# A change to a kernel

A Trainium2 kernel in raw Bass for eight cores. Each change is traced through the code before it is run; then its result is given, and at the end why.

## The inputs

From the reference program:

~~~python
kernel_name = 'mk_seq_preln_d1_jaxref_1024_4841b5'
def setup_inputs(seed: int = 0):
    np.random.seed(seed)
    _w = jnp.asarray
    def _L0_attn_setup():
        import jax, jax.numpy as jnp
        import numpy as np
        B, N, DIM = (4, 8192, 1024)
        H, DH, W = (16, 64, 128)
        INNER = H * DH
        key = jax.random.key(seed)
        k0, k1, k2, k3 = jax.random.split(key, 4)
        s = 0.02
        return {'x': jax.random.normal(k0, (B, N, DIM), jnp.float32), 'wq': jax.random.normal(k1, (DIM, INNER), jnp.float32) * s, 'wkv': jax.random.normal(k2, (DIM, 2 * INNER), jnp.float32) * s, 'wo': jax.random.normal(k3, (INNER, DIM), jnp.float32) * s, 'bo': jnp.zeros((DIM,), jnp.float32)}
    _L0_attn_in = _L0_attn_setup()
    def _L0_ffn_setup():
        import jax, jax.numpy as jnp
        import numpy as np
        BLOCK = 16
        _GRID = jnp.array([0.0, 0.5, 1.0, 1.5, 2.0, 3.0, 4.0, 6.0], dtype=jnp.float32)
        _MID = jnp.array([0.25, 0.75, 1.25, 1.75, 2.5, 3.5, 5.0], dtype=jnp.float32)
        def fp4_quant_dequant(x):
            shape = x.shape
            xb = x.reshape(shape[:-1] + (shape[-1] // BLOCK, BLOCK))
            scale = jnp.max(jnp.abs(xb), axis=-1, keepdims=True) / 6.0
            scale = jnp.maximum(scale, jnp.float32(1e-12))
            xn = xb / scale
            idx = jnp.searchsorted(_MID, jnp.abs(xn))
            q = _GRID[idx] * jnp.sign(xn) * scale
            return q.reshape(shape)
        def fp4_linear(x, w):
            xq = fp4_quant_dequant(x)
            wq = fp4_quant_dequant(w)
            return jnp.einsum('bsk,nk->bsn', xq, wq)
        key = jax.random.key(seed)
        k1, k2, k3, k4 = jax.random.split(key, 4)
        H, I = (1024, 2816)
        x = jax.random.normal(k1, (4, 4096, H), dtype=jnp.float32)
        w_gate = jax.random.normal(k2, (I, H), dtype=jnp.float32) * 0.02
        w_up = jax.random.normal(k3, (I, H), dtype=jnp.float32) * 0.02
        w_down = jax.random.normal(k4, (H, I), dtype=jnp.float32) * 0.02
        return {'x': x, 'w_gate': w_gate, 'w_up': w_up, 'w_down': w_down}
    _L0_ffn_in = _L0_ffn_setup()
    _d = {
        "L0_attn_x": _L0_attn_in["x"],
        "L0_attn_wq": _L0_attn_in["wq"],
        "L0_attn_wkv": _L0_attn_in["wkv"],
        "L0_attn_wo": _L0_attn_in["wo"],
        "L0_attn_bo": _L0_attn_in["bo"],
        "L0_ffn_w_gate": _L0_ffn_in["w_gate"],
        "L0_ffn_w_up": _L0_ffn_in["w_up"],
        "L0_ffn_w_down": _L0_ffn_in["w_down"],
    }
    _x0 = _d["L0_attn_x"]
    _d["L0_attn_x"] = jax.random.normal(jax.random.fold_in(jax.random.key(seed), 1), (32, 2048, 1024), dtype=_x0.dtype)
    del _x0
    return _d
~~~

## The kernel

This version passes the check below.

~~~python
import numpy as np
import ml_dtypes
from contextlib import ExitStack
import concourse.bass as bass
import concourse.mybir as mybir
from concourse.bass_utils import run_bass_kernel_spmd
F32 = mybir.dt.float32
BF16 = mybir.dt.bfloat16
AF = mybir.ActivationFunctionType
ALU = mybir.AluOpType
AX = mybir.AxisListType
NCORES = 8
SEQ = 2048
DM = 1024
H = 16
W = 128
FI = 2816
CHUNK = 512
PAIRS = H // 2
CPS = SEQ // CHUNK
A_WQ = 0
A_WK = 8192
A_WV = 16384
A_WO = 24576
A_XNT = 32768
A_QZ = A_XNT + 2 * 4096
A_KR = A_QZ + 2 * 512
A_VR = A_KR + 8 * 1024
VSLOTS = 9
A_VZ = A_VR + VSLOTS * 1040
A_P = A_VZ + 1040
A_PT = A_P + 4 * 1024
A_AO = A_PT + 4 * 1024
A_AOT = A_AO + 4 * 256
A_XN = A_AOT + 2 * 4096
A_JNK = A_XN + 2 * 1024
A_R = A_JNK + 1024
A_WOUT = A_R + 2 * 512
A_ZK = A_WOUT + 2 * 512
A_END = A_ZK + 128
WGQ = 0
WUQ = 22528
WDQ = 45056
F_XQT = 67584
F_XQ = F_XQT + 3 * 1024
F_HQ = F_XQ + 1024
F_HQT = F_HQ + 2 * FI
F_R = F_HQT + 2 * FI
F_END = F_R + 2 * 512
NBF = max(A_END, F_END)
Q_V = 0
Q_W = 1024
Q_S = 2048
Q_AM = 3072
Q_SC = Q_AM + 128
Q_RC = Q_SC + 256
LN = Q_RC + 128
NM = LN + 64
RS = NM + 16
EXPO = RS + 8
OV = EXPO + 8
B_XL = OV
B_XR = B_XL + 2 * 1024
B_WX = B_XR + 2 * 1024
B_BO = B_WX + 2 * 512
G_SG = OV
G_H = G_SG + 1024
G_HX = G_H + 1024
G_X1 = G_HX + 1024
G_XR = G_X1 + 2 * 1024
NF32 = max(B_BO + 1024, G_XR + 2 * 1024)
PS_D = 0
PS_AV = 1024
PS_S = 2048
LO_C = 1.15 * 4194304.0
SQ_K = float(np.sqrt(0.18 * 4194304.0))
SHRINK = -(1.0 - 2.0 ** -21)
SLICES = [(j * 512, min(512, FI - j * 512)) for j in range((FI + 511) // 512)]
NS = len(SLICES)
DOWN_K = [0, 0, 6, 6, 5, 5]
ENGS = ("sync", "scalar", "vector", "tensor", "gpsimd")
class Sem:
    def __init__(self, nc, es, name):
        self.h = es.enter_context(nc.semaphore(name))
        self.name = name
        self.n = 0
    def take(self, k=1):
        self.n += k
        return self.n
class Prog:
    def __init__(self, nc):
        self.nc = nc
        self.streams = {e: [] for e in ENGS}
    def on(self, eng, fn):
        self.streams[eng].append(fn)
    def emit(self):
        with self.nc.Block() as b:
            for eng, part in (("sync", b.sync), ("scalar", b.scalar), ("vector", b.vector),
                              ("tensor", b.tensor), ("gpsimd", b.gpsimd)):
                fns = self.streams[eng]
                part(lambda e, fns=fns: [f(e) for f in fns])
class Line:
    def __init__(self, prog, eng, sem, inline):
        self.prog, self.eng, self.sem, self.inline = prog, eng, sem, inline
        self.passed = {}
    def step(self, fn, after=()):
        n = self.sem.take(1)
        need = self.fresh(after)
        sem, inline = self.sem, self.inline
        def run(e):
            held = need[-1:] if inline else []
            for s, k in need[:len(need) - len(held)]:
                e.wait_ge(s.h, k)
            ins = fn(e)
            for s, k in held:
                ins.wait_op(s.h, k, "sem-ge")
            ins.then_inc(sem.h, 1)
        self.prog.on(self.eng, run)
        return (sem, n)
    def dma(self, fn, slot, after=()):
        n = slot.take(16)
        need = self.fresh(after)
        def run(e):
            for s, k in need:
                e.wait_ge(s.h, k)
            fn(e).then_inc(slot.h, 16)
        self.prog.on(self.eng, run)
        return (slot, n)
    def hold(self, after):
        need = self.fresh(after)
        self.prog.on(self.eng, lambda e: [e.wait_ge(s.h, k) for s, k in need])
    def fresh(self, after):
        need = []
        for tok in after:
            if tok is not None and self.passed.get(tok[0].name, 0) < tok[1]:
                self.passed[tok[0].name] = tok[1]
                need.append(tok)
        return need
class Core:
    def __init__(self, nc, es):
        self.nc, self.es = nc, es
        self.prog = Prog(nc)
        self.pe = Line(self.prog, "tensor", Sem(nc, es, "s_pe"), False)
        self.act = Line(self.prog, "scalar", Sem(nc, es, "s_act"), True)
        self.dve = Line(self.prog, "vector", Sem(nc, es, "s_dve"), True)
        self.pool = Line(self.prog, "gpsimd", Sem(nc, es, "s_pool"), False)
        self.sp = Line(self.prog, "sync", Sem(nc, es, "s_sp"), False)
        self.lines = (self.pe, self.act, self.dve, self.pool, self.sp)
        self.slots = []
        self.bfar = es.enter_context(nc.sbuf_tensor("bfar", [128, NBF], BF16))
        self.far = es.enter_context(nc.sbuf_tensor("far", [128, NF32], F32))
        self.ps = es.enter_context(nc.psum_tensor("ps", [128, 4096], F32))
        self.mask = es.enter_context(nc.sbuf_tensor("mask_sb", [W, W], BF16))
        self.ident = es.enter_context(nc.sbuf_tensor("ident_sb", [W, W], BF16))
    def ring(self, name, n):
        made = [Sem(self.nc, self.es, f"{name}{i}") for i in range(n)]
        self.slots += made
        return made
    def b(self, off, dims, part=0, np_=128):
        return bass.AP(self.bfar, part * NBF + off, [[NBF, np_]] + dims)
    def f(self, off, dims):
        return bass.AP(self.far, off, [[NF32, 128]] + dims)
    def p(self, col, dims, part=0, np_=128):
        return bass.AP(self.ps, part * 4096 + col, [[4096, np_]] + dims)
    def fence(self):
        tokens = [(ln.sem, ln.sem.n) for ln in self.lines if ln.sem.n]
        tokens += [(s, s.n) for s in self.slots if s.n]
        for ln in self.lines:
            ln.hold(tokens)
class Quant:
    def __init__(self, core, r_off):
        self.c, self.r_off = core, r_off
        self.sq, self.v, self.r = {}, {}, {}
        self.tmp = {}
    def amax(self, g, src, nw, after):
        c, nb = self.c, nw // 16
        self.tmp[g] = c.dve.step(lambda e: e.tensor_reduce(
            out=c.f(Q_AM + (g % 3) * 32, [[1, nb], [1, 1]]), in_=src,
            axis=AX.X, op=ALU.max, apply_absolute_value=True), after)
    def scale(self, g, nw):
        c, nb = self.c, nw // 16
        self.tmp[g] = c.dve.step(lambda e: e.tensor_scalar(
            out=c.f(Q_SC + (g % 3) * 32, [[1, nb]]), in0=c.f(Q_AM + (g % 3) * 32, [[1, nb]]),
            scalar1=1.0 / 6.0, scalar2=1e-12, op0=ALU.mult, op1=ALU.max), [self.tmp[g]])
    def recip(self, g, nw):
        c, nb = self.c, nw // 16
        self.tmp[g] = c.dve.step(lambda e: e.reciprocal(
            out=c.f(Q_RC + (g % 3) * 32, [[1, nb]]),
            in_=c.f(Q_SC + (g % 3) * 32, [[1, nb]])), [self.tmp[g]])
    def ratio(self, g, src, nw):
        c, nb = self.c, nw // 16
        self.v[g] = c.dve.step(lambda e: e.scalar_tensor_tensor(
            out=c.f(Q_V + (g % 2) * 512, [[16, nb], [1, 16]]), in0=src, scalar=SHRINK,
            in1=c.f(Q_RC + (g % 3) * 32, [[1, nb], [0, 16]]),
            op0=ALU.mult, op1=ALU.mult), [self.sq.get(g - 2), self.tmp[g]])
    def square(self, g, nw):
        c = self.c
        self.sq[g] = c.act.step(lambda e: e.activation(
            out=c.f(Q_W + (g % 2) * 512, [[1, nw]]), in_=c.f(Q_V + (g % 2) * 512, [[1, nw]]),
            func=AF.Square, scale=SQ_K), [self.r.get(g - 2), self.v[g]])
    def shift(self, g, nw):
        c = self.c
        self.tmp[g] = c.dve.step(lambda e: e.scalar_tensor_tensor(
            out=c.f(Q_S, [[1, nw]]), in0=c.f(Q_W + (g % 2) * 512, [[1, nw]]), scalar=LO_C,
            in1=c.f(Q_V + (g % 2) * 512, [[1, nw]]), op0=ALU.add, op1=ALU.add),
            [self.r.get(g - 1), self.sq[g]])
    def round(self, g, nw):
        c = self.c
        self.r[g] = c.dve.step(lambda e: e.scalar_tensor_tensor(
            out=c.b(self.r_off + (g % 2) * 512, [[1, nw]]),
            in0=c.f(Q_W + (g % 2) * 512, [[1, nw]]), scalar=LO_C, in1=c.f(Q_S, [[1, nw]]),
            op0=ALU.add, op1=ALU.subtract), [self.tmp[g]])
    def put(self, g, dst, nw, after):
        c, nb = self.c, nw // 16
        return c.dve.step(lambda e: e.tensor_tensor(
            out=dst, in0=c.b(self.r_off + (g % 2) * 512, [[16, nb], [1, 16]]),
            in1=c.f(Q_SC + (g % 3) * 32, [[1, nb], [0, 16]]), op=ALU.mult),
            list(after) + [self.r[g]])
def ln_scalars(c, base, col, n, stats):
    def col8(i):
        return c.f(base + i * 8 + col, [[1, n]])
    sm, ssq, rstd, bias, nm, t1, ve = (col8(i) for i in range(7))
    half = c.f(EXPO, [[1, n]])
    tok = c.pool.step(lambda e: e.tensor_scalar(
        out=nm, in0=sm, scalar1=-1.0 / DM, scalar2=None, op0=ALU.mult), stats)
    tok = c.pool.step(lambda e: e.tensor_tensor(out=t1, in0=nm, in1=nm, op=ALU.mult), [tok])
    tok2 = c.pool.step(lambda e: e.tensor_scalar(
        out=ve, in0=ssq, scalar1=1.0 / DM, scalar2=None, op0=ALU.mult), [])
    tok = c.pool.step(lambda e: e.tensor_tensor(out=ve, in0=ve, in1=t1, op=ALU.subtract),
                      [tok, tok2])
    tok = c.pool.step(lambda e: e.tensor_scalar(
        out=ve, in0=ve, scalar1=0.0, scalar2=1e-5, op0=ALU.max, op1=ALU.add), [tok])
    tok = c.pool.step(lambda e: e.tensor_tensor(out=rstd, in0=ve, in1=half, op=ALU.pow), [tok])
    tok = c.pool.step(lambda e: e.tensor_tensor(out=t1, in0=rstd, in1=rstd, op=ALU.mult), [tok])
    tok = c.pool.step(lambda e: e.tensor_tensor(out=t1, in0=t1, in1=ve, op=ALU.mult), [tok])
    tok = c.pool.step(lambda e: e.tensor_scalar(
        out=t1, in0=t1, scalar1=-0.5, scalar2=1.5, op0=ALU.mult, op1=ALU.add), [tok])
    tok = c.pool.step(lambda e: e.tensor_tensor(out=rstd, in0=rstd, in1=t1, op=ALU.mult), [tok])
    return c.pool.step(lambda e: e.tensor_tensor(out=bias, in0=nm, in1=rstd, op=ALU.mult),
                       [tok])
def attention(c, d, n_tok):
    pe, act, dve, pool, sp = c.pe, c.act, c.dve, c.pool, c.sp
    n_chunks = n_tok // CHUNK
    n_units = n_chunks * PAIRS
    n_tiles = n_tok // 128
    s_wv = c.ring("a_wv", 2)
    s_wk = c.ring("a_wk", 4)
    s_wq = c.ring("a_wq", 4)
    s_c = c.ring("a_c", 4)
    s_x = c.ring("a_x", 4)
    s_xr = c.ring("a_xr", 2)
    s_xnt = c.ring("a_xnt", 2)
    s_pt = c.ring("a_pt", 4)
    s_aot = c.ring("a_aot", 4)
    s_x1 = c.ring("a_x1", 2)
    s_wx = c.ring("a_wx", 2)
    s_wout = c.ring("a_wout", 2)
    t_x, t_xn, t_xnt, t_stat, t_lnp = {}, {}, {}, {}, {}
    t_k, t_qe, t_ke, t_ve = {}, {}, {}, {}
    t_sim, t_max, t_exp, t_pt, t_av, t_norm, t_aot = {}, {}, {}, {}, {}, {}, {}
    t_xr, t_xb, t_res, t_x1, t_wo = {}, {}, {}, {}, {}
    def xl(T, at=0):
        base = B_XR + (T - 2) * DM if T in (2, 3) else B_XL + (T % 2) * DM
        return c.f(base, [[1, DM]])
    def load_x(T):
        sem = s_x[T] if T in (2, 3) else s_x[T % 2]
        free = t_xn.get(T - 4 if T in (4, 5) else T - 2) if T >= 4 else None
        t_x[T] = sp.dma(lambda e: e.dma_start(
            out=xl(T), in_=d["x"][T * 128:(T + 1) * 128, :]), sem, [free])
    def load_w(off, src, col0, ncol, pitch, sem):
        return pool.dma(lambda e: e.dma_start(
            out=c.b(off, [[DM, 8], [1, ncol]]),
            in_=bass.AP(src.tensor, col0, [[pitch, 128], [pitch * 128, 8], [1, ncol]])), sem)
    def load_wv(h):
        return load_w(A_WV + h * 512, d["wkv"], DM + h * 512, 512, 2 * DM, s_wv[h])
    def load_wk(i):
        return load_w(A_WK + i * 256, d["wkv"], i * 256, 256, 2 * DM, s_wk[i])
    def load_wq(i):
        return load_w(A_WQ + i * 256, d["wq"], i * 256, 256, DM, s_wq[i])
    t_wv, t_wk, t_wq = {}, {}, {}
    for T in range(4):
        load_x(T)
    t_mask = sp.dma(lambda e: e.dma_start(out=c.mask[:], in_=d["mask"]), s_c[0])
    t_ident = sp.dma(lambda e: e.dma_start(out=c.ident[:], in_=d["ident"]), s_c[1])
    t_wv[0] = load_wv(0)
    for i in range(2):
        t_wk[i] = load_wk(i)
        t_wq[i] = load_wq(i)
    t_wv[1] = load_wv(1)
    for i in range(2, 4):
        t_wk[i] = load_wk(i)
        t_wq[i] = load_wq(i)
    t_bo = pool.dma(lambda e: e.dma_start(
        out=c.f(B_BO, [[1, DM]]), in_=bass.AP(d["bo"].tensor, 0, [[0, 128], [1, DM]])), s_c[2])
    t_wo_w = load_w(A_WO, d["wo"], 0, DM, DM, s_c[3])
    for off, size in ((A_ZK, 128), (A_VZ, 1040)):
        t_zero = dve.step(lambda e, off=off, size=size: e.memset(c.b(off, [[1, size]]), 0.0))
    t_half = dve.step(lambda e: e.memset(c.f(EXPO, [[1, 8]]), -0.5))
    t_const = dve.step(lambda e: e.memset(
        c.b(A_VR + 64, [[65, (VSLOTS + 1) * 16], [1, 1]]), 1.0), [t_zero])
    pool.hold([t_half])
    def square_sum(T):
        col = T % 4
        t_stat[T] = act.step(lambda e: e.activation(
            out=c.b(A_JNK, [[1, DM]]), in_=xl(T), func=AF.Square,
            accum_out=c.f(LN + 8 + col, [[1, 1]])),
            [t_lnp.get(T - 4), t_stat.get(T - 1), t_x[T]])
    def plain_sum(T):
        col = T % 4
        t_stat[T] = act.step(lambda e: e.activation(
            out=c.b(A_JNK, [[1, DM]]), in_=xl(T), func=AF.Copy,
            accum_out=c.f(LN + col, [[1, 1]])), [t_stat[T]])
    def scalars(T):
        tok = ln_scalars(c, LN, T % 4, 2, [t_xn.get(T - 4), t_xn.get(T - 3), t_stat[T], t_stat[T + 1]])
        t_lnp[T] = t_lnp[T + 1] = tok
    def normalize(T):
        sl, col = T % 2, T % 4
        t_xn[T] = act.step(lambda e: e.activation(
            out=c.b(A_XN + sl * DM, [[1, DM]]), in_=xl(T),
            func=AF.Identity, bias=c.f(LN + 24 + col, [[1, 1]]),
            scale=c.f(LN + 16 + col, [[1, 1]])), [t_xnt.get(T - 2), t_lnp[T]])
    def turn_x(T):
        cc, t = T // 4, T % 4
        t_xnt[T] = sp.dma(lambda e: e.dma_start_transpose(
            out=c.b(A_XNT + (cc % 2) * 4096 + t * 128, [[512, 8], [1, 128]]),
            in_=c.b(A_XN + (T % 2) * DM, [[1, DM]])), s_xnt[T % 2],
            [t_k.get((cc - 2) * 8 + 7), t_xn[T]])
    def turn_x_pe(T):
        t, col = T % 4, PS_S + (T % 2) * 1024
        def fn(e):
            for k in range(8):
                ins = e.matmul(c.p(col + k * 128, [[1, 128]]),
                               c.b(A_XN + (T % 2) * DM + k * 128, [[1, 128]]), c.ident[:],
                               start=True, stop=True)
            return ins
        tok = pe.step(fn, [t_ident, t_xnt.get(T - 2), t_xn[T]])
        t_xnt[T] = dve.step(lambda e: e.tensor_copy(
            out=c.b(A_XNT + t * 128, [[512, 8], [1, 128]]),
            in_=c.p(col, [[128, 8], [1, 128]])), [tok])
    bank_free = [None, None]
    count = [0]
    def group(lhs, rhs, after):
        bank = count[0] % 2
        count[0] += 1
        col = PS_D + bank * 512
        def fn(e):
            for k in range(8):
                ins = e.matmul(c.p(col, [[1, 512]]), lhs(k), rhs(k),
                               start=(k == 0), stop=(k == 7))
            return ins
        return bank, col, pe.step(fn, list(after) + [bank_free[bank]])
    def xnt_tokens(cc):
        return [t_xnt[cc * 4 + t] for t in range(4)]
    def proj_q(n):
        cc, p = n // 8, n % 8
        xo = A_XNT + (cc % 2) * 4096
        bank, col, tok = group(lambda k: c.b(A_WQ + k * DM + p * 128, [[1, 128]]),
                               lambda k: c.b(xo + k * 512, [[1, 512]]),
                               [t_wq[p // 2]] + xnt_tokens(cc))
        return lambda: evac_q(n, bank, col, tok)
    def evac_q(n, bank, col, tok):
        t_qe[n] = bank_free[bank] = act.step(lambda e: e.activation(
            out=c.b(A_QZ + (n % 2) * 512, [[1, 512]]), in_=c.p(col, [[1, 512]]),
            func=AF.Copy, scale=0.125), [t_sim.get((n - 2, 1)), tok])
    def proj_k(n):
        cc, p = n // 8, n % 8
        xo = A_XNT + (cc % 2) * 4096
        bank, col, tok = group(lambda k: c.b(A_WK + k * DM + p * 128, [[1, 128]]),
                               lambda k: c.b(xo + k * 512, [[1, 512]]),
                               [t_wk[p // 2]] + xnt_tokens(cc))
        t_k[n] = tok
        t_ke[n] = bank_free[bank] = dve.step(lambda e: e.tensor_copy(
            out=c.b(A_KR + p * 1024 + (cc % 2) * 512, [[1, 512]]), in_=c.p(col, [[1, 512]])),
            [t_sim.get((n - 8, 0)), t_sim.get((n - 16, 1)), tok])
    def proj_v(T, half):
        cc, t = T // 4, T % 4
        xo = A_XNT + (cc % 2) * 4096
        bank, col, tok = group(lambda k: c.b(xo + k * 512 + t * 128, [[1, 128]]),
                               lambda k: c.b(A_WV + k * DM + half * 512, [[1, 512]]),
                               [t_wv[half], t_xnt[T]])
        return lambda: evac_v(T, half, bank, col, tok)
    def evac_v(T, half, bank, col, tok):
        after = T - VSLOTS + 1
        old = t_av[(after // 4 * 8 + 7, after % 4 // 2)] if after > 0 else None
        t_ve[(T, half)] = bank_free[bank] = act.step(lambda e: e.activation(
            out=c.b(A_VR + (T % VSLOTS) * 1040 + half * 520, [[65, 8], [1, 64]]),
            in_=c.p(col, [[64, 8], [1, 64]]), func=AF.Copy), [old, t_const, tok])
    def proj_o(T, half):
        cc, t = T // 4, T % 4
        ao = A_AOT + (cc % 2) * 4096
        bank, col, tok = group(lambda k: c.b(ao + k * 512 + t * 128, [[1, 128]]),
                               lambda k: c.b(A_WO + k * DM + half * 512, [[1, 512]]),
                               [t_wo_w] + [t_aot[(cc * 8 + k, t // 2)] for k in range(8)])
        t_wo[(T, half)] = tok
        xr = c.f(B_XR + (T % 2) * DM + half * 512, [[1, 512]])
        t_res[(T, half)] = bank_free[bank] = dve.step(lambda e: e.tensor_tensor(
            out=xr, in0=xr, in1=c.p(col, [[1, 512]]), op=ALU.add), [t_xb[T], tok])
        if half == 1:
            t_x1[T] = pool.dma(lambda e: e.dma_start(
                out=d["x1s"][T * 128:(T + 1) * 128, :],
                in_=c.f(B_XR + (T % 2) * DM, [[1, DM]])), s_x1[T % 2], [t_res[(T, 1)]])
    def load_xr(T):
        t_xr[T] = sp.dma(lambda e: e.dma_start(
            out=c.f(B_XR + (T % 2) * DM, [[1, DM]]),
            in_=d["x"][T * 128:(T + 1) * 128, :]), s_xr[T % 2],
            [t_x1[T - 2] if T >= 2 else t_xn[T + 2]])
    def add_bo(T):
        xr = c.f(B_XR + (T % 2) * DM, [[1, DM]])
        t_xb[T] = pool.step(lambda e: e.tensor_tensor(
            out=xr, in0=xr, in1=c.f(B_BO, [[1, DM]]), op=ALU.add), [t_bo, t_xr[T]])
    def order(n, w):
        swapped = w == 0 and (n // 8) % CPS != 0 and (n // 8) % 2 == 0
        return (128, 0) if swapped else (0, 128)
    def scores(n, hf):
        cc, p = n // 8, n % 8
        kb = A_KR + p * 1024
        qb = A_QZ + (n % 2) * 512
        def fn(e):
            for wi in range(2):
                w = 2 * hf + wi
                here = (cc % 2) * 512 + w * 128
                for j in range(2):
                    def half(off, dims, j=j):
                        return c.b(off, dims, j * 64, 64)
                    lhs = half(qb + w * 128, [[1, 128]])
                    out = PS_S + (2 * hf + j) * 512 + wi * 256
                    if w == 0 and cc % CPS == 0:
                        e.matmul(c.p(out, [[1, 128]]), lhs, half(A_ZK, [[1, 128]]),
                                 start=True, stop=False)
                        e.matmul(c.p(out + 128, [[1, 128]]), lhs, half(kb + here, [[1, 128]]),
                                 start=False, stop=False)
                    elif here == 0:
                        e.matmul(c.p(out, [[1, 256]]), lhs, half(kb, [[896, 2], [1, 128]]),
                                 start=(wi == 0), stop=False)
                    else:
                        e.matmul(c.p(out, [[1, 256]]), lhs, half(kb + here - 128, [[1, 256]]),
                                 start=(wi == 0), stop=False)
            at = [order(n, 2 * hf + wi)[1] for wi in range(2)]
            for j in range(2):
                col = PS_S + (2 * hf + j) * 512
                ins = e.matmul(c.p(col + at[0], [[256 + at[1] - at[0], 2], [1, 128]]), c.mask[:],
                               bass.AP(c.ident, 0, [[W, 128], [0, 2], [1, 128]]),
                               start=False, stop=True)
            return ins
        t_sim[(n, hf)] = pe.step(fn, [t_const, t_mask, t_ident, t_qe[n], t_ke[n],
                                      t_exp.get((n - 1, hf))])
    def rowmax(n, hf):
        s = (2 * n + hf) % 4
        t_max[(n, hf)] = dve.step(lambda e: e.tensor_reduce(
            out=c.f(NM + s * 4, [[1, 4], [1, 1]]),
            in_=c.p(PS_S + hf * 1024, [[256, 4], [1, 256]]),
            axis=AX.X, op=ALU.max, negate=True), [t_exp.get((n - 2, hf)), t_sim[(n, hf)]])
    def expo(n, hf, ks):
        s = (2 * n + hf) % 4
        for i in ks:
            t_exp[(n, hf)] = act.step(lambda e, i=i: e.activation(
                out=c.b(A_P + s * 1024 + i * 256, [[1, 256]]),
                in_=c.p(PS_S + hf * 1024 + i * 256, [[1, 256]]), func=AF.Exp,
                bias=c.f(NM + s * 4 + i, [[1, 1]]), scale=1.0),
                [t_pt.get((n - 2, hf)), t_max[(n, hf)]])
    def turn_p(n, hf):
        s = (2 * n + hf) % 4
        t_pt[(n, hf)] = sp.dma(lambda e: e.dma_start_transpose(
            out=c.b(A_PT + s * 1024, [[128, 8], [1, 128]]),
            in_=c.b(A_P + s * 1024, [[1, 1024]])), s_pt[s],
            [t_av.get((n - 2, hf)), t_exp[(n, hf)]])
    def weighted(n, hf):
        cc, p = n // 8, n % 8
        s = (2 * n + hf) % 4
        col = PS_AV + hf * 512
        vh = (2 * p) // 8
        tiles = [cc * 4 + 2 * hf + k for k in (-1, 0, 1)]
        vtok = [t_ve[(T, vh)] for T in tiles if T >= cc // CPS * CPS * 4]
        def fn(e):
            for wi in range(2):
                w = 2 * hf + wi
                T = cc * 4 + w
                cur = A_VR + (T % VSLOTS) * 1040
                prev = A_VR + ((T - 1) % VSLOTS) * 1040
                if w == 0 and cc % CPS == 0:
                    prev = A_VZ
                at = order(n, w)
                for j in range(2):
                    i = wi * 2 + j
                    hcol = (2 * p + j) * 65
                    pt = A_PT + s * 1024 + (j * 2 + wi) * 256
                    e.matmul(c.p(col + i * 65, [[1, 65]]), c.b(pt + at[0], [[1, 128]]),
                             c.b(prev + hcol, [[1, 65]]), start=True, stop=False)
                    ins = e.matmul(c.p(col + i * 65, [[1, 65]]), c.b(pt + at[1], [[1, 128]]),
                                   c.b(cur + hcol, [[1, 65]]), start=False, stop=True)
            return ins
        t_av[(n, hf)] = pe.step(fn, vtok + [t_norm.get((n - 1, hf)), t_pt[(n, hf)]])
    def divide(n, hf):
        s = (2 * n + hf) % 4
        col = PS_AV + hf * 512
        tok = dve.step(lambda e: e.reciprocal(
            out=c.f(RS + hf * 4, [[1, 4], [1, 1]]), in_=c.p(col + 64, [[65, 4], [1, 1]])),
            [t_norm.get((n - 1, hf)), t_av[(n, hf)]])
        t_norm[(n, hf)] = dve.step(lambda e: e.tensor_tensor(
            out=c.b(A_AO + s * 256, [[64, 4], [1, 64]]), in0=c.p(col, [[65, 4], [1, 64]]),
            in1=c.f(RS + hf * 4, [[1, 4], [0, 64]]), op=ALU.mult),
            [t_aot.get((n - 2, hf)), tok])
    def turn_ao(n, hf):
        cc, p = n // 8, n % 8
        s = (2 * n + hf) % 4
        free = t_wo.get((cc * 4 - 5, 1))
        t_aot[(n, hf)] = sp.dma(lambda e: e.dma_start_transpose(
            out=c.b(A_AOT + (cc % 2) * 4096 + p * 512 + hf * 256, [[128, 2], [1, 128]]),
            in_=c.b(A_AO + s * 256, [[1, 256]])), s_aot[s], [free, t_norm[(n, hf)]])
    jobs = []
    for src, dst, rows, cols in ((d["wgate"], d["wgqs"], FI, DM), (d["wup"], d["wuqs"], FI, DM),
                                 (d["wdown"], d["wdqs"], DM, FI)):
        for i in range(rows // 128):
            for at in range(0, cols, 512):
                jobs.append((src, dst, i * 128, at, min(512, cols - at), cols))
    q = Quant(c, A_R)
    t_wx, t_wq_out, t_wst = {}, {}, {}
    def load_wx(g):
        src, _, r0, at, nw, cols = jobs[g]
        t_wx[g] = sp.dma(lambda e: e.dma_start(
            out=c.f(B_WX + (g % 2) * 512, [[1, nw]]),
            in_=src[r0:r0 + 128, at:at + nw]), s_wx[g % 2], [q.v.get(g - 2)])
    squares = []
    def rounding():
        load_wx(0)
        load_wx(1)
        for g in range(len(jobs) + 1):
            cur, prev = g < len(jobs), g >= 1
            if cur:
                nw = jobs[g][4]
                src = c.f(B_WX + (g % 2) * 512, [[16, nw // 16], [1, 16]])
                q.amax(g, src, nw, [t_wx[g]])
                yield
            if prev:
                src_, dst, r0, at, pw, _ = jobs[g - 1]
                if squares:
                    squares.pop()()
                q.shift(g - 1, pw)
                yield
            if cur:
                q.scale(g, nw)
            if prev:
                q.round(g - 1, pw)
                yield
            if cur:
                q.recip(g, nw)
            if prev:
                so = (g - 1) % 2
                tok = q.put(g - 1, c.b(A_WOUT + so * 512, [[16, pw // 16], [1, 16]]), pw,
                            [t_wst.get(g - 3)])
                t_wst[g - 1] = pool.dma(lambda e, so=so, dst=dst, r0=r0, at=at, pw=pw: e.dma_start(
                    out=dst[r0:r0 + 128, at:at + pw],
                    in_=c.b(A_WOUT + so * 512, [[1, pw]])), s_wout[so], [tok])
                yield
            if cur:
                q.ratio(g, src, nw)
                squares.append(lambda g=g, nw=nw: q.square(g, nw))
                if g + 2 < len(jobs):
                    load_wx(g + 2)
                yield
    passes = rounding()
    total = len(jobs) * 5
    done = [0]
    def fill(share):
        while done[0] < share * total and done[0] <= total + 8:
            done[0] += 1
            if next(passes, "end") == "end":
                break
    def flush():
        while squares:
            squares.pop()()
    for T in (0, 1):
        square_sum(T)
        plain_sum(T)
    scalars(0)
    for T in (2, 3):
        square_sum(T)
        plain_sum(T)
    scalars(2)
    for T in range(4):
        normalize(T)
        turn_x_pe(T)
        if T < 2:
            load_x(T + 4)
    for T in range(4):
        proj_v(T, 0)()
    later = proj_q(0)
    later()
    proj_k(0)
    for T in (4, 5):
        square_sum(T)
        plain_sum(T)
    scalars(4)
    for T in (4, 5):
        normalize(T)
        turn_x(T)
        load_x(T + 2)
    for T in (6, 7):
        square_sum(T)
        plain_sum(T)
    scalars(6)
    head = 0.03
    fill(head)
    for n in range(n_units + 1):
        cc, p = n // 8, n % 8
        live = n < n_units
        nxt = n + 1 < n_units
        more = live and cc + 1 < n_chunks
        base1, base2 = (cc + 1) * 4, (cc + 2) * 4
        ahead = live and base2 < n_tiles
        def upto(part):
            fill(head + (1 - head) * min(1.0, (n + part) / (n_units - 2)))
        extra = []
        if more and p in (0, 1, 4, 5):
            T = base1 + {0: 0, 1: 1, 4: 2, 5: 3}[p]
            extra = [(proj_v, T, 0), (proj_v, T, 1)]
        if live and p in (2, 3, 6, 7) and cc >= 1:
            T = base1 - 8 + {2: 0, 3: 1, 6: 2, 7: 3}[p]
            extra = [(proj_o, T, 0), (proj_o, T, 1)]
        if p in (2, 3) and cc == 0:
            extra = [(proj_v, 2 * p - 4, 1), (proj_v, 2 * p - 3, 1)]
        first = second = None
        if ahead and p in (2, 3, 6, 7):
            T = base2 + {2: 0, 3: 1, 6: 2, 7: 3}[p]
            first, second = (lambda T=T: square_sum(T)), (lambda T=T: plain_sum(T))
        if ahead and p in (4, 5):
            first = lambda T=base2 + p - 4: normalize(T)
        if more and p in (0, 1):
            first = lambda T=base1 + 2 + p: normalize(T)
        if live:
            scores(n, 0)
            rowmax(n, 0)
        if nxt:
            later = proj_q(n + 1)
        flush()
        upto(0.2)
        if live:
            expo(n, 0, (0, 1))
        if nxt:
            later()
        if n >= 1:
            weighted(n - 1, 0)
            divide(n - 1, 0)
        if live:
            expo(n, 0, (2, 3))
            turn_p(n, 0)
        if n >= 1:
            turn_ao(n - 1, 0)
        if first:
            first()
        upto(0.4)
        if nxt:
            proj_k(n + 1)
        if live:
            scores(n, 1)
            rowmax(n, 1)
        flush()
        later = None
        if extra:
            later = extra[0][0](*extra[0][1:])
        upto(0.6)
        if live:
            expo(n, 1, (0, 1))
        if later:
            later()
        if n >= 1:
            weighted(n - 1, 1)
            divide(n - 1, 1)
        if live:
            expo(n, 1, (2, 3))
            turn_p(n, 1)
        if n >= 1:
            turn_ao(n - 1, 1)
        upto(0.8)
        if extra:
            later = extra[1][0](*extra[1][1:])
            if later:
                later()
        if second:
            second()
        if more and p in (0, 1):
            turn_x(base1 + 2 + p)
        if ahead and p in (0, 1):
            load_x(base2 + p)
        if ahead and p in (4, 5):
            load_x(base2 + p - 2)
        if ahead and p in (3, 7):
            scalars(base2 + (0 if p == 3 else 2))
        if ahead and p == 7:
            turn_x(base2)
            turn_x(base2 + 1)
        if live and p in (0, 1, 4, 5) and cc >= 1:
            T = base1 - 8 + {0: 0, 1: 1, 4: 2, 5: 3}[p]
            load_xr(T)
            add_bo(T)
        upto(1.0)
    fill(2.0)
    for T in range(n_tiles - 4, n_tiles):
        load_xr(T)
        add_bo(T)
        for half in range(2):
            proj_o(T, half)
def ffn(c, d, n_tiles):
    pe, act, dve, pool, sp = c.pe, c.act, c.dve, c.pool, c.sp
    s_wg = c.ring("f_wg", NS)
    s_wu = c.ring("f_wu", NS)
    s_wd = c.ring("f_wd", NS)
    s_xqt = c.ring("f_xqt", 3)
    s_hqt = c.ring("f_hqt", 2)
    s_x1 = c.ring("f_x1", 2)
    s_xr = c.ring("f_xr", 2)
    s_out = c.ring("f_out", 2)
    t_wg, t_wu, t_wd = {}, {}, {}
    t_x1, t_stat, t_lnp, t_app = {}, {}, {}, {}
    t_xqt, t_hqt, t_xr, t_out = {}, {}, {}, {}
    t_gate, t_up, t_down = {}, {}, {}
    t_silu, t_h, t_res = {}, {}, {}
    def load_w(j):
        ns, nw = SLICES[j]
        t_wg[j] = sp.dma(lambda e: e.dma_start_transpose(
            out=c.b(WGQ + ns, [[FI, 8], [1, nw]]), in_=d["wgqs"][ns:ns + nw, :]), s_wg[j])
        t_wu[j] = sp.dma(lambda e: e.dma_start_transpose(
            out=c.b(WUQ + ns, [[FI, 8], [1, nw]]), in_=d["wuqs"][ns:ns + nw, :]), s_wu[j])
    def load_wd(j):
        lo = sum(DOWN_K[:j])
        nk = DOWN_K[j]
        t_wd[j] = sp.dma(lambda e: e.dma_start_transpose(
            out=c.b(WDQ + lo * DM, [[DM, nk], [1, DM]]),
            in_=d["wdqs"][:, lo * 128:(lo + nk) * 128]), s_wd[j])
    def load_x1(t):
        t_x1[t] = sp.dma(lambda e: e.dma_start(
            out=c.f(G_X1 + (t % 2) * DM, [[1, DM]]),
            in_=d["x1s"][t * 128:(t + 1) * 128, :]), s_x1[t % 2], [t_app.get((t - 2, 1))])
    def stats(t):
        x1 = c.f(G_X1 + (t % 2) * DM, [[1, DM]])
        dump = c.f(G_HX, [[1, DM]])
        tok = act.step(lambda e: e.activation(
            out=dump, in_=x1, func=AF.Square,
            accum_out=c.f(LN + 8 + t % 2, [[1, 1]])),
            [t_lnp.get(t - 2), hx_free[0], t_stat.get(t - 1), t_x1[t]])
        hx_free[0] = t_stat[t] = act.step(lambda e: e.activation(
            out=dump, in_=x1, func=AF.Copy,
            accum_out=c.f(LN + t % 2, [[1, 1]])), [tok])
    def scalars(t):
        t_lnp[t] = ln_scalars(c, LN, t % 2, 1, [t_app.get((t - 2, 1)), t_stat[t]])
    def turn_xq(t):
        t_xqt[t] = sp.dma(lambda e: e.dma_start_transpose(
            out=c.b(F_XQT + (t % 3) * DM, [[128, 8], [1, 128]]),
            in_=c.b(F_XQ, [[1, DM]])), s_xqt[t % 3],
            [t_up.get((t - 3, NS - 1)), done_q[("x", t, 1)]])
    def turn_hq(t):
        sl = t % 2
        t_hqt[t] = sp.dma(lambda e: e.dma_start_transpose(
            out=c.b(F_HQT + sl * FI, [[128, 22], [1, 128]]),
            in_=c.b(F_HQ + sl * FI, [[1, FI]])), s_hqt[sl],
            [t_down.get(t - 2), done_q[("h", t, NS - 1)]])
    def load_xr(t):
        t_xr[t] = sp.dma(lambda e: e.dma_start(
            out=c.f(G_XR + (t % 2) * DM, [[1, DM]]),
            in_=d["x1s"][t * 128:(t + 1) * 128, :]), s_xr[t % 2], [t_out.get(t - 2)])
    def proj(t, j, woff, wtok, col, after):
        ns, nw = SLICES[j]
        xo = F_XQT + (t % 3) * DM
        def fn(e):
            for k in range(8):
                ins = e.matmul(c.p(col, [[1, nw]]), c.b(xo + k * 128, [[1, 128]]),
                               c.b(woff + k * FI + ns, [[1, nw]]),
                               start=(k == 0), stop=(k == 7))
            return ins
        return pe.step(fn, [wtok[j], t_xqt[t]] + list(after))
    def down(t, j):
        lo = sum(DOWN_K[:j])
        col = 3072
        ho = F_HQT + (t % 2) * FI
        def fn(e):
            for k in range(lo, lo + DOWN_K[j]):
                for half in range(2):
                    ins = e.matmul(c.p(col + half * 512, [[1, 512]]),
                                   c.b(ho + k * 128, [[1, 128]]),
                                   c.b(WDQ + k * DM + half * 512, [[1, 512]]),
                                   start=(k == 0), stop=(k == 21))
            return ins
        t_down[t] = pe.step(fn, [t_wd[j], t_hqt[t], t_res.get(t - 1)])
    done_v, done_r, done_sq, done_q = {}, {}, {}, {}
    pairs = []
    free_h, hx_free = [None, None], [None]
    def width(sl):
        return SLICES[sl[2]][1] if sl[0] == "h" else 512
    def source(sl, i, nw, blocked):
        base = (G_H if sl[0] == "h" else G_HX) + i * 512
        return c.f(base, [[16, nw // 16], [1, 16]] if blocked else [[1, nw]])
    def gate_up(t, j):
        nw = SLICES[j][1]
        i = t * NS + j
        t_gate[i] = proj(t, j, WGQ, t_wg, (i % 2) * 512, [t_silu.get(i - 2)])
        t_silu[i] = act.step(lambda e: e.activation(
            out=c.f(G_SG + (i % 2) * 512, [[1, nw]]), in_=c.p((i % 2) * 512, [[1, nw]]),
            func=AF.Silu), [t_h.get(i - 2), t_gate[i]])
        t_up[(t, j)] = proj(t, j, WUQ, t_wu, 1024 + (i % 4) * 512, [t_h.get(i - 4)])
    def apply_ln(t):
        for j in range(2):
            t_app[(t, j)] = act.step(lambda e, j=j: e.activation(
                out=c.f(G_HX + j * 512, [[1, 512]]),
                in_=c.f(G_X1 + (t % 2) * DM + j * 512, [[1, 512]]),
                func=AF.Identity, bias=c.f(LN + 24 + t % 2, [[1, 1]]),
                scale=c.f(LN + 16 + t % 2, [[1, 1]])), [hx_free[0], t_lnp[t]])
    def squares():
        for i, sl in enumerate(pairs[-1]):
            nw = width(sl)
            done_sq[sl] = act.step(lambda e, i=i, nw=nw: e.activation(
                out=c.f(Q_W + i * 512, [[1, nw]]), in_=c.f(Q_V + i * 512, [[1, nw]]),
                func=AF.Square, scale=SQ_K),
                [done_r.get(pairs[-2][i]) if len(pairs) > 1 else None, done_v[sl]])
    def step(pair):
        k = len(pairs)
        prev = pairs[-1] if pairs else ()
        am, sc, rc = Q_AM + (k % 2) * 64, Q_SC + (k % 4) * 64, Q_RC + (k % 2) * 64
        nbs = [width(sl) // 16 for sl in pair]
        free_am = done_v.get(pairs[-2][-1]) if k >= 2 and pairs[-2] else None
        tok = {}
        for i, sl in enumerate(pair):
            kind, t, j = sl
            if kind == "h":
                n, nw = t * NS + j, width(sl)
                t_h[n] = tok[i] = dve.step(lambda e, n=n, i=i, nw=nw, sl=sl: e.tensor_tensor(
                    out=source(sl, i, nw, False), in0=c.f(G_SG + (n % 2) * 512, [[1, nw]]),
                    in1=c.p(1024 + (n % 4) * 512, [[1, nw]]), op=ALU.mult),
                    [free_h[i], t_silu[n], t_up[(t, j)]])
            else:
                tok[i] = t_app[(t, j)]
        for i, sl in enumerate(pair):
            tok[i] = dve.step(lambda e, i=i, sl=sl: e.tensor_reduce(
                out=c.f(am + i * 32, [[1, nbs[i]], [1, 1]]),
                in_=source(sl, i, nbs[i] * 16, True),
                axis=AX.X, op=ALU.max, apply_absolute_value=True), [free_am, tok[i]])
        if pair:
            nb = sum(nbs)
            last = done_q.get(pairs[-4][-1]) if k >= 4 else None
            tok_s = dve.step(lambda e: e.tensor_scalar(
                out=c.f(sc, [[1, nb]]), in0=c.f(am, [[1, nb]]), scalar1=1.0 / 6.0,
                scalar2=1e-12, op0=ALU.mult, op1=ALU.max), [last, tok[0], tok[1]])
            tok_r = dve.step(lambda e: e.reciprocal(
                out=c.f(rc, [[1, nb]]), in_=c.f(sc, [[1, nb]])), [tok_s])
        shifted = {}
        for i, sl in enumerate(prev):
            nw = width(sl)
            shifted[i] = dve.step(lambda e, i=i, nw=nw: e.scalar_tensor_tensor(
                out=c.f(Q_S + i * 512, [[1, nw]]), in0=c.f(Q_W + i * 512, [[1, nw]]),
                scalar=LO_C, in1=c.f(Q_V + i * 512, [[1, nw]]), op0=ALU.add, op1=ALU.add),
                [done_r.get(pairs[-2][i]) if k >= 2 else None, done_sq[sl]])
        for i, sl in enumerate(prev):
            nw = width(sl)
            free = done_q.get(pairs[-2][i]) if k >= 2 else None
            done_r[sl] = dve.step(lambda e, i=i, nw=nw: e.scalar_tensor_tensor(
                out=c.b(F_R + i * 512, [[1, nw]]), in0=c.f(Q_W + i * 512, [[1, nw]]),
                scalar=LO_C, in1=c.f(Q_S + i * 512, [[1, nw]]), op0=ALU.add, op1=ALU.subtract),
                [free, shifted[i]])
        for i, sl in enumerate(pair):
            done_v[sl] = dve.step(lambda e, i=i, sl=sl: e.scalar_tensor_tensor(
                out=c.f(Q_V + i * 512, [[16, nbs[i]], [1, 16]]),
                in0=source(sl, i, nbs[i] * 16, True), scalar=SHRINK,
                in1=c.f(rc + i * 32, [[1, nbs[i]], [0, 16]]), op0=ALU.mult, op1=ALU.mult),
                [done_sq.get(prev[i]) if prev else None, shifted.get(i), tok_r])
            if sl[0] == "h":
                free_h[i] = done_v[sl]
            else:
                hx_free[0] = done_v[sl]
        for i, sl in enumerate(prev):
            kind, t, j = sl
            pb = width(sl) // 16
            psc = Q_SC + ((k - 1) % 4) * 64 + i * 32
            if kind == "h":
                dst, held = F_HQ + (t % 2) * FI + j * 512, t_hqt.get(t - 2)
            else:
                dst, held = F_XQ + j * 512, t_xqt.get(t - 1)
            done_q[sl] = pool.step(lambda e, i=i, dst=dst, psc=psc, pb=pb: e.tensor_tensor(
                out=c.b(dst, [[16, pb], [1, 16]]), in0=c.b(F_R + i * 512, [[16, pb], [1, 16]]),
                in1=c.f(psc, [[1, pb], [0, 16]]), op=ALU.mult),
                [held, done_r[prev[-1]], done_v[pair[-1]] if pair else None])
        if prev:
            kind, t, j = prev[-1]
            if kind == "x":
                turn_xq(t)
            elif j == NS - 1:
                turn_hq(t)
        pairs.append(tuple(pair))
    def residual(t):
        sl = t % 2
        xr = c.f(G_XR + sl * DM, [[1, DM]])
        t_res[t] = dve.step(lambda e: e.tensor_tensor(
            out=xr, in0=xr, in1=c.p(3072, [[1, DM]]), op=ALU.add), [t_xr[t], t_down[t]])
        t_out[t] = pool.dma(lambda e: e.dma_start(
            out=d["out"][t * 128:(t + 1) * 128, :], in_=xr), s_out[sl], [t_res[t]])
    def x_pair(t):
        return (("x", t, 0), ("x", t, 1))
    load_x1(0)
    load_x1(1)
    for j in range(NS):
        load_w(j)
    for t in range(2):
        stats(t)
        scalars(t)
    apply_ln(0)
    step(x_pair(0))
    load_x1(2)
    stats(2)
    scalars(2)
    squares()
    apply_ln(1)
    step(x_pair(1))
    load_x1(3)
    for t in range(n_tiles + 3):
        if 0 <= t - 2 < n_tiles:
            load_xr(t - 2)
        live = t < n_tiles
        back = 0 <= t - 2 < n_tiles
        if live:
            gate_up(t, 0)
            gate_up(t, 1)
        if t - 3 >= 0:
            residual(t - 3)
        if t <= n_tiles:
            squares()
            step((("h", t, 0), ("h", t, 1)) if live else ())
        if t + 3 < n_tiles:
            stats(t + 3)
            scalars(t + 3)
        if t + 2 < n_tiles:
            apply_ln(t + 2)
            if t + 4 < n_tiles:
                load_x1(t + 4)
        if live:
            gate_up(t, 2)
        if t == 0:
            for k in range(2, NS):
                load_wd(k)
        if back:
            down(t - 2, 2)
        if t + 2 < n_tiles:
            squares()
            step(x_pair(t + 2))
        if live:
            gate_up(t, 3)
        if back:
            down(t - 2, 3)
        if live:
            squares()
            step((("h", t, 2), ("h", t, 3)))
        for j in (4, 5):
            if live:
                gate_up(t, j)
            if back:
                down(t - 2, j)
        if live:
            squares()
            step((("h", t, 4), ("h", t, 5)))
    pool.hold([(s, s.n) for s in s_out])
def build_program(n_seq):
    n_tok = n_seq * SEQ
    nc = bass.Bass("TRN2", target_bir_lowering=False)
    d = {}
    for name, shape in (("x", [n_tok, DM]), ("wq", [DM, DM]), ("wkv", [DM, 2 * DM]),
                        ("wo", [DM, DM]), ("bo", [1, DM]), ("wgate", [FI, DM]),
                        ("wup", [FI, DM]), ("wdown", [DM, FI])):
        d[name] = nc.dram_tensor(name, shape, F32, kind="ExternalInput").ap()
    d["mask"] = nc.dram_tensor("mask01", [W, W], BF16, kind="ExternalInput").ap()
    d["ident"] = nc.dram_tensor("ident", [W, W], BF16, kind="ExternalInput").ap()
    d["out"] = nc.dram_tensor("out", [n_tok, DM], F32, kind="ExternalOutput").ap()
    d["x1s"] = nc.dram_tensor("x1s", [n_tok, DM], F32).ap()
    d["wgqs"] = nc.dram_tensor("wgqs", [FI, DM], BF16).ap()
    d["wuqs"] = nc.dram_tensor("wuqs", [FI, DM], BF16).ap()
    d["wdqs"] = nc.dram_tensor("wdqs", [DM, FI], BF16).ap()
    with ExitStack() as es:
        c = Core(nc, es)
        attention(c, d, n_tok)
        c.fence()
        ffn(c, d, n_tok // 128)
        c.fence()
        c.prog.emit()
    return nc
def _mask01():
    jc = np.arange(W)[:, None]
    i = np.arange(W)[None, :]
    return np.where(i >= jc, 0.0, -30000.0).astype(ml_dtypes.bfloat16)
def _ident():
    return np.eye(W, dtype=ml_dtypes.bfloat16)
def kernel(L0_attn_x, L0_attn_wq, L0_attn_wkv, L0_attn_wo, L0_attn_bo,
           L0_ffn_w_gate, L0_ffn_w_up, L0_ffn_w_down):
    x = np.ascontiguousarray(np.asarray(L0_attn_x, dtype=np.float32))
    B, N, D = x.shape
    n_seq = B // NCORES
    shards = x.reshape(NCORES, n_seq * N, D)
    wq = np.ascontiguousarray(np.asarray(L0_attn_wq, dtype=np.float32))
    wkv = np.ascontiguousarray(np.asarray(L0_attn_wkv, dtype=np.float32))
    wo = np.ascontiguousarray(np.asarray(L0_attn_wo, dtype=np.float32))
    bo = np.ascontiguousarray(
        np.asarray(L0_attn_bo, dtype=np.float32)).reshape(1, DM)
    wg = np.ascontiguousarray(np.asarray(L0_ffn_w_gate, dtype=np.float32))
    wu = np.ascontiguousarray(np.asarray(L0_ffn_w_up, dtype=np.float32))
    wd = np.ascontiguousarray(np.asarray(L0_ffn_w_down, dtype=np.float32))
    m01 = _mask01()
    idn = _ident()
    nc = build_program(n_seq)
    in_maps = [{"x": shards[i], "wq": wq, "wkv": wkv, "wo": wo, "bo": bo,
                "wgate": wg, "wup": wu, "wdown": wd, "mask01": m01,
                "ident": idn}
               for i in range(NCORES)]
    res = run_bass_kernel_spmd(nc, in_maps, core_ids=list(range(NCORES)))
    out = np.concatenate([np.asarray(r["out"]) for r in res.results], axis=0)
    return out.reshape(B, N, D).astype(np.float32)
~~~

## The check

Each version is built for the chip and then run in the instruction-level simulator with its race detector on. The run must end, and the outputs must be finite and agree with the reference within bounds. A version can fail by a data race, a semaphore race, a deadlock, NaN or inf, wrong values, a read of memory that it has not written, or a refusal by the build. The simulator fills memory that was never written with NaN and refuses most reads of bytes that still belong to an earlier tile.

## Change 1, to the kernel above

~~~diff
--- before.py
+++ after.py
@@ -436,11 +436,13 @@
                         e.matmul(c.p(out, [[1, 256]]), lhs, half(kb + here - 128, [[1, 256]]),
                                  start=(wi == 0), stop=False)
             at = [order(n, 2 * hf + wi)[1] for wi in range(2)]
-            for j in range(2):
-                col = PS_S + (2 * hf + j) * 512
-                ins = e.matmul(c.p(col + at[0], [[256 + at[1] - at[0], 2], [1, 128]]), c.mask[:],
-                               bass.AP(c.ident, 0, [[W, 128], [0, 2], [1, 128]]),
-                               start=False, stop=True)
+            for turn in range(2):
+                for i in range(2):
+                    col = PS_S + (2 * hf + (i + turn) % 2) * 512
+                    ins = e.matmul(c.p(col + at[0], [[256 + at[1] - at[0], 2], [1, 128]]),
+                                   bass.AP(c.mask, i * 64 * W, [[W, 64], [1, 128]]),
+                                   bass.AP(c.ident, i * 64 * W, [[W, 64], [0, 2], [1, 128]]),
+                                   start=False, stop=(turn == 1))
             return ins
         t_sim[(n, hf)] = pe.step(fn, [t_const, t_mask, t_ident, t_qe[n], t_ke[n],
                                       t_exp.get((n - 1, hf))])
~~~

### Trace

1. One hunk, in `scores`. The two mask matmuls (one per bank j, K=128, `start=False, stop=True`) become four matmuls with K=64. The loop is `turn` 0..1 and `i` 0..1. The bank is `2*hf + (i+turn)%2` above `PS_S`. The stationary operand is `mask` rows `i*64..i*64+63`, and the moving operand is `ident` over the same rows, repeated twice by step 0. `stop=(turn == 1)`. The waits, `s_pe` and the `t_sim` token are unchanged.

2. Banks by hand. `PS_S` = 2048 columns is bank 4. For hf=0:
- turn 0, i 0: column 2048, bank 4, rows 0-63.
- turn 0, i 1: column 2560, bank 5, rows 64-127.
- turn 1, i 0: bank 5, rows 0-63.
- turn 1, i 1: bank 4, rows 64-127.

For hf=1 the same order falls on banks 6, 7, 7, 6. Each bank receives both halves of the contraction once.

3. Values. The output is `lhsT.T @ rhs`, the sum over k of mask[k,m]·ident[k,n]. Rows 0-63 give columns n<64 the mask and add zero elsewhere; rows 64-127 do the reverse. The sum equals the former K=128 product exactly.

4. Written-bits. All four matmuls have `start=False`. Were the bits set on the target columns? For n=0, hf=0, w=0: the `A_ZK` matmul has `start=True` and clears bank 4, then the matmul at `out + 128` writes and sets columns 128-255. wi=1 writes columns 256-511. `at` = [128, 128], so the output is `[[256, 2], [1, 128]]` from column 128, covering 128-255 and 384-511, all written. For a swapped unit (n=16, cc=2): `at` = [0, 128], step 384, columns 0-127 and 384-511, also written by the 256-wide matmuls. For the last unit, n=127 (cc=15, odd), `at` = [128, 128]. The new matmuls therefore accumulate. Each bank's last write carries stop, so no group is left open.

5. Operands. `mask` and `ident` are [128, 128] bf16, so offset `64*W` is partition 64 and dim 0 steps one row. Both operands start at the same partition, 0 or 64, which is a legal row tile position. The output starts at partition 0 with M=128 and N=256 fp32, inside one bank. Both tensors are written whole by DMAs, and `t_mask` and `t_ident` remain in the step's `after` list. No space is added, so a build refusal on operands has no ground.

6. Neighbours on TensorE. The score matmuls before the mask use `half(...)` with `part = j*64`: j=0 is row tile 0 writing bank `2*hf`, and j=1 is row tile 64 writing bank `2*hf+1`. In the old code each row tile kept its own bank, and the mask matmuls spanned all 128 rows. The new sequence for hf=0, as (row tile, bank), is:
- scores wi=1: (0, 4), (64, 5)
- mask: (0, 4), (64, 5), (0, 5), (64, 4)

7. Do two row tiles now write one bank? The second mask matmul is (64, bank 5) and the third, directly after it, is (0, bank 5). Both have M=128, so both cover all four quadrants, and both write the same 256 columns. The pair (0, 4) and (64, 4) is the same case, three positions apart.

8. What orders that pair? In `Line.step`, the `pe` line has `inline` False. It waits on `need` before `fn(e)` and attaches `then_inc` to the last instruction only. Inside `fn` there is no wait and no drain between the matmuls, so only queue order remains. The Trainium skill, TensorE: Matmul & The Clock Gate, says matmuls start and end in program order, but matmuls on distinct row groups run concurrently, starting about 4 ns apart. Program order therefore does not separate the write of (64, 5) from that of (0, 5), each streaming 256 columns.

9. The Trainium skill, PSUM — Partial Sum Buffer, states that different row tiles cannot access one bank at the same time and that software has to synchronise them. It records the collision error for such writes at four or more fp32 columns per matmul. No line in the changed code provides that synchronisation. The conflict is present in the first call, `scores(0, 0)`, and in each of the 256 calls after it.

10. Remaining places. The returned `ins` is the last matmul, (64, bank 4), and matmuls end in program order, so `rowmax` waiting on `t_sim` still covers all four. Semaphore counts are unchanged at one increment per step, so no wait changes its meaning and no cycle appears. The new scores are still held off by `t_exp.get((n - 1, hf))` until the readers of the previous scores are done.

11. Weighing. Arithmetic, written-bits, operand legality and semaphores close. The fault that stands is two adjacent TensorE writes from different row tiles into one PSUM bank with no semaphore between them, first in bank 5 at n=0. It is fixed in the instruction stream and does not depend on the schedule. Whether the checker follows row tiles is not printed, which leaves some chance of a pass, since the values are right when run in sequence. The forecast is a PSUM bank conflict reported as a race.

Verdict before the run: it fails with a data race (chance of passing: 22 in 100).

### Result

The version failed with a data race.

~~~text
PsumBankConflict: PSUM bank conflict (core 0): PE WRITE(ps) and the earlier PE WRITE(ps) both use PSUM bank 5, partitions 0-31, and nothing orders them: the earlier instruction is PE instruction #88 and engine PE is only synchronized with PE instructions through #80. PSUM collision: two Tensor Engine matmuls from different row tiles (stationary operands at SBUF partitions 64 and 0, tiling mode 64x128) write the same PSUM bank quadrant (partitions 0-127 and 0-127) without ordering. The PE array runs different row tiles of one tiling mode concurrently; on trn2 this is NRT error 1004 (PSUM_COLLISION) at 4 or more fp32 columns per matmul and silently wrong sums at 1-2 columns.
Prior Instruction I-13372 :  PE Matmult out=[dt.float32@ps_set+2688:[[4096, 128], [256, 2], [1, 128]]] in=[dt.bfloat16@ident_sb_set+8192:[[128, 64], [0, 2], [1, 128]], dt.bfloat16@mask_sb_set+8192:[[128, 64], [1, 128]]] start_tensor_calc=False stop_tensor_calc=False tile_size=(64, 128) tile_position=(64, 0) 
Current Instruction I-13373 :  PE Matmult out=[dt.float32@ps_set+2688:[[4096, 128], [256, 2], [1, 128]]] in=[dt.bfloat16@ident_sb_set:[[128, 64], [0, 2], [1, 128]], dt.bfloat16@mask_sb_set:[[128, 64], [1, 128]]] start_tensor_calc=False stop_tensor_calc=True tile_size=(64, 128) tile_position=(0, 0) 
~~~

## Trying a fix

Steps 7 to 9 found this. Instruction #88 is the turn 0 mask matmul (row 64, bank 5), column 2688 = 2560 + 128; the next one has `tile_position=(0, 0)`. A repair needs a PE wait on turn 0's completion before turn 1, covering bank 4's pair too.

~~~diff
--- before.py
+++ after.py
@@ -436,15 +436,17 @@
                         e.matmul(c.p(out, [[1, 256]]), lhs, half(kb + here - 128, [[1, 256]]),
                                  start=(wi == 0), stop=False)
+            return mask_turn(e, 0)
+        def mask_turn(e, turn):
             at = [order(n, 2 * hf + wi)[1] for wi in range(2)]
-            for turn in range(2):
-                for i in range(2):
-                    col = PS_S + (2 * hf + (i + turn) % 2) * 512
-                    ins = e.matmul(c.p(col + at[0], [[256 + at[1] - at[0], 2], [1, 128]]),
-                                   bass.AP(c.mask, i * 64 * W, [[W, 64], [1, 128]]),
-                                   bass.AP(c.ident, i * 64 * W, [[W, 64], [0, 2], [1, 128]]),
-                                   start=False, stop=(turn == 1))
+            for i in range(2):
+                col = PS_S + (2 * hf + (i + turn) % 2) * 512
+                ins = e.matmul(c.p(col + at[0], [[256 + at[1] - at[0], 2], [1, 128]]),
+                               bass.AP(c.mask, i * 64 * W, [[W, 64], [1, 128]]),
+                               bass.AP(c.ident, i * 64 * W, [[W, 64], [0, 2], [1, 128]]),
+                               start=False, stop=(turn == 1))
             return ins
-        t_sim[(n, hf)] = pe.step(fn, [t_const, t_mask, t_ident, t_qe[n], t_ke[n],
-                                      t_exp.get((n - 1, hf))])
+        tok = pe.step(fn, [t_const, t_mask, t_ident, t_qe[n], t_ke[n],
+                           t_exp.get((n - 1, hf))])
+        t_sim[(n, hf)] = pe.step(lambda e: mask_turn(e, 1), [tok])
     def rowmax(n, hf):
         s = (2 * n + hf) % 4
~~~

The first step's increment sits on the last turn 0 matmul, and matmuls finish in order, so the wait orders turn 1 after both earlier banks' writes. `rowmax` waits for the second step; the next scores follow through `t_exp`. `s_pe` gains 256 counts, but every token is taken dynamically. The wait depends only on earlier PE work, so no cycle arises. The remaining risk is an unexpected limit in how the detector credits a wait on the engine's own semaphore. Chance of passing: 92 in 100.

The patched version passed the check.

The pass confirms the wait on `tok` between the turns, in banks 4 to 7, and the values of the four-way split; the patched version was not run on a chip. The patch cures the fault. It gives up overlap between turn 0 and turn 1, while the two row tiles inside a turn may still overlap. "A repair needs a PE wait" is too strong: the K=128 mask matmuls of the first kernel also avoid the fault, but they take back the split. With the split as written a wait or an explicit drain is needed, since each bank needs the products of both mask halves, which lie at different start partitions.

## Why change 1 failed

The rule that decides the case is in the Trainium skill, PSUM — Partial Sum Buffer, and the message agrees with it: different row tiles of one tiling mode may not write one bank × quadrant unsynchronised.

Before the change, `PS_S + (2 * hf + j) * 512` gave the K=64 score matmuls one bank per row tile, and the mask matmuls spanned all 128 rows.

These matmuls write 256 fp32 columns each, above the four from which that page records error 1004, so a chip should raise it too (not run).

The trace in hindsight. The forecast was right. Steps 7 and 8 decided it.

Step 9 miscounts: "each of the 256 calls after it". With 128 units × 2 halves there are 256 calls in all, so 255 follow the first.

The result settles the doubt of step 11: the checker follows row tiles. It also confirms step 5, since the build accepted the operands. The bank 4 pair of step 7 is not reported. The failing run did not test the values and written-bits of steps 3 and 4. The patched version issues the same matmuls in the same order, and its pass bears them out.

To carry over. When matmuls use row tiles at different start partitions, as the K=64 halves do here, list (row tile, PSUM bank, quadrants) for all matmuls that no wait separates, across steps too. Two row tiles of one tiling mode may write one bank × quadrant only with synchronisation between them, such as the semaphore wait here.
